# Image patches loaded by DMA straight into a double-buffered column layout, replacing the staging tile and the ScalarE regrouping copies

A Trainium2 kernel in raw Bass, reviewed for correctness before it was run.

## The reference

~~~python
import numpy as np
import jax
import jax.numpy as jnp
def _softmax(x, axis=-1):
    return jax.nn.softmax(x, axis=axis)
def _gelu(x):
    return jax.nn.gelu(x, approximate=True)
def _silu(x):
    return jax.nn.silu(x)
def _sigmoid(x):
    return jax.nn.sigmoid(x)
def _layernorm(x, axis=-1, eps=1e-05):
    m = jnp.mean(x, axis=axis, keepdims=True)
    v = jnp.var(x, axis=axis, keepdims=True)
    return (x - m) / jnp.sqrt(v + eps)
def _scatter_add(tgt, idx, src, axis=0):
    return tgt.at[idx].add(src)
def _segment_sum(src, seg, n):
    return jax.ops.segment_sum(src, seg, n)
kernel_name = 'mk_early_fusion_d1_tok_img1024_r4_eeb9f0'
def setup_inputs(seed: int=0):
    np.random.seed(seed)
    _w = jnp.asarray
    def _rec_inputs():
        import jax
        import jax.numpy as jnp
        _rk = jax.random.key(seed)
        x = -0.00016672 + 0.999947 * jax.random.normal(jax.random.fold_in(_rk, 1), (64, 3, 224, 224), jnp.float32)
        txt = -6.7295e-12 + 0.999995 * jax.random.normal(jax.random.fold_in(_rk, 2), (64, 77, 256), jnp.float32)
        return (x, txt)
    x, txt = _rec_inputs()
    def _L0_tok_setup():
        import jax, jax.numpy as jnp
        import numpy as np
        EPS = 1e-05
        PH = PW = 16
        def _layernorm(x, g, b):
            mu = jnp.mean(x, axis=-1, keepdims=True)
            var = jnp.mean(jnp.square(x - mu), axis=-1, keepdims=True)
            return (x - mu) * jax.lax.rsqrt(var + EPS) * g + b
        key = jax.random.key(seed)
        k1, k2 = jax.random.split(key)
        B, C, H, W_ = (64, 3, 96, 96)
        patch_dim, input_dim = (C * PH * PW, 256)
        img = jax.random.normal(k1, (B, C, H, W_), dtype=jnp.float32)
        W = jax.random.normal(k2, (patch_dim, input_dim), dtype=jnp.float32) * patch_dim ** (-0.5)
        return {'img': img, 'ln1_g': jnp.ones((patch_dim,), jnp.float32), 'ln1_b': jnp.zeros((patch_dim,), jnp.float32), 'W': W, 'b': jnp.zeros((input_dim,), jnp.float32), 'ln2_g': jnp.ones((input_dim,), jnp.float32), 'ln2_b': jnp.zeros((input_dim,), jnp.float32)}
    _L0_tok_all = _L0_tok_setup()
    _L0_tok_in = {k: v for k, v in _L0_tok_all.items() if k in ('ln1_g', 'ln1_b', 'W', 'b', 'ln2_g', 'ln2_b')}
    del _L0_tok_all
    def _L0_attn_setup():
        import jax, jax.numpy as jnp
        import numpy as np
        import math
        N, S, E, H = (4, 1024, 256, 16)
        D = E // H
        key = jax.random.key(seed)
        ks = jax.random.split(key, 9)
        w = 1.0 / math.sqrt(E)
        mk = lambda k, shape: jax.random.normal(k, shape, jnp.float32) * w
        return {'x': jax.random.normal(ks[0], (N, S, E), jnp.float32), 'Wq': mk(ks[1], (E, E)), 'bq': mk(ks[2], (E,)), 'Wk': mk(ks[3], (E, E)), 'bk': mk(ks[4], (E,)), 'Wv': mk(ks[5], (E, E)), 'bv': mk(ks[6], (E,)), 'Wo': mk(ks[7], (E, E)), 'bo': mk(ks[8], (E,))}
    _L0_attn_all = _L0_attn_setup()
    _L0_attn_in = {k: v for k, v in _L0_attn_all.items() if k in ('Wq', 'bq', 'Wk', 'bk', 'Wv', 'bv', 'Wo', 'bo')}
    del _L0_attn_all
    def _L0_ffn_setup():
        import jax, jax.numpy as jnp
        import numpy as np
        DIM = 256
        def _reference_tuple_inner(x, W_r, W_k, W_v, mu_r, mu_k):
            B, T, C = x.shape
            x_prev = jnp.concatenate([jnp.zeros((B, 1, C), x.dtype), x[:, :-1, :]], axis=1)
            xr = mu_r * x + (1.0 - mu_r) * x_prev
            xk = mu_k * x + (1.0 - mu_k) * x_prev
            r = jax.nn.sigmoid(jnp.einsum('btc,dc->btd', xr, W_r))
            k = jnp.einsum('btc,dc->btd', xk, W_k)
            k_act = jnp.square(jax.nn.relu(k))
            out = r * jnp.einsum('btc,dc->btd', k_act, W_v)
            new_state = x[:, -1, :]
            return (out, new_state)
        key = jax.random.key(seed)
        ks = jax.random.split(key, 6)
        B, T, C = (8, 512, DIM)
        x = jax.random.normal(ks[0], (B, T, C), dtype=jnp.float32)
        s = 1.0 / np.sqrt(C)
        W_r = jax.random.uniform(ks[1], (C, C), jnp.float32, -s, s)
        W_k = jax.random.uniform(ks[2], (C, C), jnp.float32, -s, s)
        W_v = jax.random.uniform(ks[3], (C, C), jnp.float32, -s, s)
        mu_r = jax.random.uniform(ks[4], (C,), jnp.float32)
        mu_k = jax.random.uniform(ks[5], (C,), jnp.float32)
        return {'x': x, 'W_r': W_r, 'W_k': W_k, 'W_v': W_v, 'mu_r': mu_r, 'mu_k': mu_k}
    _L0_ffn_all = _L0_ffn_setup()
    _L0_ffn_in = {k: v for k, v in _L0_ffn_all.items() if k in ('W_r', 'W_k', 'W_v', 'mu_r', 'mu_k')}
    del _L0_ffn_all
    return {'x': x, 'txt': txt, 'L0_tok_ln1_g': _L0_tok_in['ln1_g'], 'L0_tok_ln1_b': _L0_tok_in['ln1_b'], 'L0_tok_W': _L0_tok_in['W'], 'L0_tok_b': _L0_tok_in['b'], 'L0_tok_ln2_g': _L0_tok_in['ln2_g'], 'L0_tok_ln2_b': _L0_tok_in['ln2_b'], 'L0_attn_Wq': _L0_attn_in['Wq'], 'L0_attn_bq': _L0_attn_in['bq'], 'L0_attn_Wk': _L0_attn_in['Wk'], 'L0_attn_bk': _L0_attn_in['bk'], 'L0_attn_Wv': _L0_attn_in['Wv'], 'L0_attn_bv': _L0_attn_in['bv'], 'L0_attn_Wo': _L0_attn_in['Wo'], 'L0_attn_bo': _L0_attn_in['bo'], 'L0_ffn_W_r': _L0_ffn_in['W_r'], 'L0_ffn_W_k': _L0_ffn_in['W_k'], 'L0_ffn_W_v': _L0_ffn_in['W_v'], 'L0_ffn_mu_r': _L0_ffn_in['mu_r'], 'L0_ffn_mu_k': _L0_ffn_in['mu_k']}
def reference(x, txt, L0_tok_ln1_g, L0_tok_ln1_b, L0_tok_W, L0_tok_b, L0_tok_ln2_g, L0_tok_ln2_b, L0_attn_Wq, L0_attn_bq, L0_attn_Wk, L0_attn_bk, L0_attn_Wv, L0_attn_bv, L0_attn_Wo, L0_attn_bo, L0_ffn_W_r, L0_ffn_W_k, L0_ffn_W_v, L0_ffn_mu_r, L0_ffn_mu_k):
    import jax
    import jax.numpy as jnp
    def _L0_tok_ref(img, ln1_g, ln1_b, W, b, ln2_g, ln2_b):
        import jax, jax.numpy as jnp
        import numpy as np
        EPS = 1e-05
        PH = PW = 16
        def _layernorm(x, g, b):
            mu = jnp.mean(x, axis=-1, keepdims=True)
            var = jnp.mean(jnp.square(x - mu), axis=-1, keepdims=True)
            return (x - mu) * jax.lax.rsqrt(var + EPS) * g + b
        B, C, H, Wd = img.shape
        x = img.reshape(B, C, H // PH, PH, Wd // PW, PW)
        x = jnp.transpose(x, (0, 2, 4, 3, 5, 1))
        x = x.reshape(B, -1, PH * PW * C)
        x = _layernorm(x, ln1_g, ln1_b)
        x = jnp.einsum('bnd,de->bne', x, W) + b
        x = _layernorm(x, ln2_g, ln2_b)
        return x
    def _L0_attn_ref(x, Wq, bq, Wk, bk, Wv, bv, Wo, bo):
        import jax, jax.numpy as jnp
        import numpy as np
        import math
        N, S, E, H = (4, 1024, 256, 16)
        D = E // H
        n, s, e = x.shape
        h, d = (H, D)
        scale = 1.0 / math.sqrt(d)
        def proj(W, b):
            y = jnp.einsum('nse,fe->nsf', x, W) + b
            return y.reshape(n, s, h, d).transpose(0, 2, 1, 3)
        Q = proj(Wq, bq)
        K = proj(Wk, bk)
        V = proj(Wv, bv)
        scores = jnp.einsum('nqhd,nkhd->nhqk', Q, K) * scale
        attn = jax.nn.softmax(scores, axis=-1)
        out = jnp.einsum('nhql,nlhd->nqhd', attn, V)
        out = out.reshape(n, s, e)
        return jnp.einsum('nse,fe->nsf', out, Wo) + bo
    def _L0_ffn_ref(x, W_r, W_k, W_v, mu_r, mu_k):
        import jax, jax.numpy as jnp
        import numpy as np
        DIM = 256
        def _reference_tuple_inner(x, W_r, W_k, W_v, mu_r, mu_k):
            B, T, C = x.shape
            x_prev = jnp.concatenate([jnp.zeros((B, 1, C), x.dtype), x[:, :-1, :]], axis=1)
            xr = mu_r * x + (1.0 - mu_r) * x_prev
            xk = mu_k * x + (1.0 - mu_k) * x_prev
            r = jax.nn.sigmoid(jnp.einsum('btc,dc->btd', xr, W_r))
            k = jnp.einsum('btc,dc->btd', xk, W_k)
            k_act = jnp.square(jax.nn.relu(k))
            out = r * jnp.einsum('btc,dc->btd', k_act, W_v)
            new_state = x[:, -1, :]
            return (out, new_state)
        return _reference_tuple_inner(x, W_r, W_k, W_v, mu_r, mu_k)[0]
    h = _L0_tok_ref(x, L0_tok_ln1_g, L0_tok_ln1_b, L0_tok_W, L0_tok_b, L0_tok_ln2_g, L0_tok_ln2_b)
    h = jnp.concatenate([h, txt], axis=1)
    h = h + _L0_attn_ref(_layernorm(h, axis=-1), L0_attn_Wq, L0_attn_bq, L0_attn_Wk, L0_attn_bk, L0_attn_Wv, L0_attn_bv, L0_attn_Wo, L0_attn_bo)
    h = h + _L0_ffn_ref(_layernorm(h, axis=-1), L0_ffn_W_r, L0_ffn_W_k, L0_ffn_W_v, L0_ffn_mu_r, L0_ffn_mu_k)
    return h
_drawn_inputs = setup_inputs
def setup_inputs(seed=0):
    import zlib
    import numpy as np
    out = dict(_drawn_inputs(seed))
    spreads = {'L0_tok_ln1_g': (1.0, 0.2),
     'L0_tok_ln1_b': (0.0, 0.1),
     'L0_tok_b': (0.0, 0.1),
     'L0_tok_ln2_g': (1.0, 0.2),
     'L0_tok_ln2_b': (0.0, 0.1)}
    factors = {'L0_attn_bq': 3.132, 'L0_attn_bk': 2.919, 'L0_ffn_W_r': 2.736, 'L0_ffn_mu_r': 5.722}
    for name, (base, spread) in spreads.items():
        noise = np.random.default_rng([zlib.crc32(name.encode()), seed]).standard_normal(out[name].shape)
        drawn = base * np.exp(spread * noise) if base else spread * noise
        out[name] = jnp.asarray(drawn.astype(out[name].dtype))
    for name, factor in factors.items():
        out[name] = (out[name] * factor).astype(out[name].dtype)
    return out
~~~

## The kernel before

This version passed the check below.

Parts that the change does not touch are left out, as marked.

~~~python
from contextlib import ExitStack
import concourse.bass as bass
from concourse import mybir
F32 = mybir.dt.float32
F32R = mybir.dt.float32r
ALU = mybir.AluOpType
ACT = mybir.ActivationFunctionType
AX = mybir.AxisListType
IMAGES, CH, SIDE = 64, 3, 224
PS = 16
GRID = SIDE // PS
PATCHES = GRID * GRID
HALF = PS // 2
XROWS = 2 * CH * GRID
KCH = 2 * CH
PDIM = KCH * 128
TXT = 77
T = PATCHES + TXT
TP = T + 1
E = 256
HEADS, HD = 16, 16
TT = 91
TILES = T // TT
LASTP = PATCHES - 2 * TT
GT = 8
GROUPS = 36
TG = GT * GROUPS
ROWS = GROUPS // 4
PARTS = [(0, 12), (12, 24), (24, 36)]
OUTS = 4 + 3
AVW = GT * (HD + 1)
QKV = 3 * HD
NQ = HEADS * QKV // 2
EPS = 1e-5
SLOT = 82
AT = dict(
    load=349, xcols=[365, 409, 424], stats=[367, 368, 369, 370, 398, 412, 420], sums=439, x=[408, 423, 428],
    xh=[410, 428, 438], xl=[425, 434, 442], tok=[443, 445], yt=[448, 450], stat=444, statc=444, rstd1=452,
    txt=461, y=[452, 453, 454], yn=[453, 455, 456], st2=[454, 457, 458], mv2=460, rstd2=462, hg=[462, 463, 468],
    h=[466, 470, 471], st3=[469, 472, 473], mv3=475, rstd3=478, xn=[482, 483, 485], xt=[486, 487], xnh=[488, 489],
    xnl=[489, 490], hb=535, qkv=[492, 497, 499, 502, 503, 504], qb=[497, 498, 500, 505, 508, 509], qkv_out=[502,
    506, 514], qkv_in=[515, 519, 520], spread=[531, 533, 534, 540, 548, 550, 551, 552], s=[564, 567, 570],
    mx=[567, 574, 581], sub=[570, 577, 583], exp=[572, 583, 586], pt=[580, 588, 591], ptc=[587, 594, 600],
    av=[595, 599, 600], rec=[599, 601, 605], osb=[600, 604, 607], o_out=610, o_in=614, ont=[621, 622], onh=[623,
    625], onl=[628, 629], wo=[631, 639, 640], h2=[638, 643, 646], st4=[645, 647, 648], mv4=650, rstd4=655, z=[657,
    658, 662], zt=[664, 665], ztc=[666, 667], d=[669, 673], mix=[670, 676, 677, 679], mixh=[675, 677, 678, 690],
    mixl=[682, 683, 684, 694], k=[685, 686], kr=[691, 692], ksq=[697, 703], kah=[702, 709], kal=[705, 715],
    r=[702, 706, 724], rt=[706, 713, 725], val=[716, 723, 726], rv=[724, 739, 742], add=[736, 739, 777], out=[746,
    750, 790])
BANK = dict(
    x=[3, 0, 1], tok=[1, 3], stat=[4], y=[7, 4, 7], xt=[6, 2], qkv=[7, 1, 2, 7, 2, 5], s=[3, 4, 0], pt=[6, 7, 4],
    av=[3, 6, 7], ont=[2, 1], wo=[5, 4, 2], zt=[4, 1], k=[5, 2], r=[4, 4, 7], val=[0, 1, 5])
XCUT = [(0, 5), (5, 10), (10, 14)]
# ... lines 54 to 59 left out
class Signal:
    def __init__(self, ctx, nc, name, per, primed=False, unit=1):
        self.sem = ctx.enter_context(nc.semaphore(name))
        self.per, self.unit = per * unit, unit
        self.base = 2 * self.per if primed else 0
    def wait(self, eng, n, count):
        eng.wait_ge(self.sem, n * self.per + (self.base + count * self.unit))
    def done(self, ins):
        ins.then_inc(self.sem, self.unit)
        return ins
def fusion_kernel(nc, x, txt, ln1_g, ln1_b, tok_w, tok_b, ln2_g, ln2_b, wq, bq, wk, bk, wv, bv, wo, bo,
                  w_r, w_k, w_v, mu_r, mu_k, out):
    with ExitStack() as ctx:
        def sb(name, shape, dt=F32):
            return ctx.enter_context(nc.sbuf_tensor(name, shape, dt))
        def sig(name, per, primed=False, unit=1):
            return Signal(ctx, nc, name, per, primed, unit)
        ident = sb("ident", [128, 128])
        ones = sb("ones", [128, 128])
        rowmask = sb("rowmask", [XROWS, GRID])
        tokmask = sb("tokmask", [128, GT])
        g2b, b2b, c0b, bob = (sb(n, [128, E]) for n in ("g2b", "b2b", "c0b", "bob"))
        bqkv = sb("bqkv", [128, HEADS, QKV])
        mus = sb("mus", [128, 2, 2])
        small = sb("small", [128, 16])
        epst, minus, powt = (small[:, k:k + TILES] for k in (0, 4, 8))
        wtok = sb("wtok", [128, 2, KCH, E], F32R)
        wqkv = sb("wqkv", [128, 2, 2, HEADS * QKV], F32R)
        wmat = {n: sb(n, [128, 2, 2, E], F32R) for n in ("woT", "wrT", "wkfT", "wvfT")}
        xim = sb("xim", [XROWS, HALF * SIDE])
        xcols = sb("xcols", [XROWS, GRID * 128])
        xst = sb("xst", [XROWS, GRID, 6])
        xs = sb("xs", [XROWS, 2, GRID])
        xtmp = sb("xtmp", [XROWS, 2, GRID])
        xspread = sb("xspread", [XROWS, 2, GRID, GRID])
        xT = sb("xT", [128, 2, KCH * GRID, GRID], F32R)
        stat1 = sb("stat1", [TT, TILES, 2])
        var1 = sb("var1", [TT, 2, TILES])
        rstd1 = sb("rstd1", [TT, TILES])
        yT = sb("yT", [128, 2, PATCHES])
        bn2, bn3, bn4 = (sb(n, [TT, TILES, 6]) for n in ("bn2", "bn3", "bn4"))
        mv2, mv3, mv4 = (sb(n, [TT, TILES, 2]) for n in ("mv2", "mv3", "mv4"))
        ve2, ve3, ve4 = (sb(n, [TT, TILES]) for n in ("ve2", "ve3", "ve4"))
        rs2, rs3, rs4 = (sb(n, [TT, TILES]) for n in ("rs2", "rs3", "rs4"))
        nm3, nm4 = (sb(n, [TT, TILES]) for n in ("nm3", "nm4"))
        yxn = sb("yxn", [TT, TILES, E])
# ... lines 106 to 127 left out
        r = sb("r", [TT, TILES, E])
        rv = sb("rv", [TT, TILES, E])
        def bank(name):
            return ctx.enter_context(nc.psum_tensor(name, [128, 512], F32))
        banks = [bank(f"bank{i}") for i in range(8)]
        qkv_dram = nc.dram_tensor("qkv_dram", (TG, HEADS, QKV), F32, kind="Internal").ap()
        o_dram = nc.dram_tensor("o_dram", (HEADS, T, HD), F32, kind="Internal").ap()
        raw_in = ctx.enter_context(nc.semaphore("raw_in"))
        prep_pe = ctx.enter_context(nc.semaphore("prep_pe"))
        prep_dve = ctx.enter_context(nc.semaphore("prep_dve"))
        prep_pool = ctx.enter_context(nc.semaphore("prep_pool"))
        ready = ctx.enter_context(nc.semaphore("ready"))
        settled = ctx.enter_context(nc.semaphore("settled"))
        def settle(eng):
            eng.sem_inc(settled, 1)
        x_in = sig("x_in", 2, unit=16)
        txt_in = sig("txt_in", 1, unit=16)
        x_stats = sig("x_stats", 1, True)
        sums_pool = sig("sums_pool", 8, True)
        x_cols = sig("x_cols", 3, True)
        x_tr = sig("x_tr", 3, True)
        x_hi = sig("x_hi", 3)
        x_lo = sig("x_lo", 3)
        stat_pe = sig("stat_pe", 1, True)
        stat_sb = sig("stat_sb", 2)
        rstd1_pool = sig("rstd1_pool", 5, True)
        tok_pe = sig("tok_pe", 2, True)
        yT_sb = sig("yT_sb", 2)
        y_pe = sig("y_pe", 3, True)
        y_sb = sig("y_sb", 3, True)
        st2 = sig("st2", 3)
        mv2_sb = sig("mv2_sb", 3)
        rs2_pool = sig("rs2_pool", 2, True)
        hg = sig("hg", 3)
        h_sb = sig("h_sb", 3, True)
# ... lines 163 to 170 left out
        qkv_sb = sig("qkv_sb", 6, True)
        qkv_out = [sig(f"qkv_out{c}", 1, True, unit=16) for c in range(TILES)]
        qkv_in = sig("qkv_in", 3, True, unit=16)
        hb_sb = sig("hb_sb", 1, True)
        kvb_sb = sig("kvb_sb", 8, True)
# ... lines 176 to 183 left out
        o_sb = sig("o_sb", 3, True)
        o_out = sig("o_out", OUTS, True, unit=16)
        on_in = sig("on_in", 1, True, unit=16)
        on_pe = sig("on_pe", 2, True)
        on_hi = sig("on_hi", 2)
# ... lines 189 to 213 left out
        READ = dict(x=x_lo, tok=yT_sb, stat=stat_sb, y=y_sb, xt=xn_lo, qkv=qkv_sb, s=s_sub, pt=pt_sb, av=o_sb,
# ... lines 215 to 217 left out
        JOBS = sorted(((kind, j) for kind in BANK for j in range(len(BANK[kind]))), key=lambda job: step_of(*job) % SLOT)
# ... lines 219 to 222 left out
        FIRST = max(offsets) // SLOT + 1
        LAST = IMAGES + min(offsets) // SLOT
        LAST -= (LAST - FIRST) % 2
        END = IMAGES + max(offsets) // SLOT
# ... lines 227 to 239 left out
        WEIGHTS = [wq, wk, wv, wo, w_r, w_k, w_v]
        rawsq = flat[:, 3584:3584 + 7 * 2 * E].rearrange("p (n a e) -> p n a e", n=7, a=2)
        DVE_TOK = KCH + 1 + KCH + 1 + KCH + 2
        RAWS = 4 + 2 + 7 + 2 + 7 + 1
        @block.sync
        def _(sp):
            with nc.allow_non_contiguous_dma(reason="small vectors, once"):
                for c in range(2):
                    sp.dma_start(lnt[:, 3 * c:3 * c + 3], ln1_g[384 * c:384 * c + 384].rearrange("(p c) -> p c", c=CH)).then_inc(raw_in, 16)
                    sp.dma_start(lnt[:, 6 + 3 * c:9 + 3 * c], ln1_b[384 * c:384 * c + 384].rearrange("(p c) -> p c", c=CH)).then_inc(raw_in, 16)
                for s, v in ((0, mu_k), (1, mu_r)):
                    sp.dma_start(mus[:, s, :], v.rearrange("(k p) -> p k", p=128)).then_inc(raw_in, 16)
                for dst, v in ((g2b[:, :], ln2_g), (b2b[:, :], ln2_b), (c0b[:, :], tok_b), (bob[:, :], bo),
                               (bnat[:, 0, :], bq), (bnat[:, 1, :], bk), (bnat[:, 2, :], bv)):
                    sp.dma_start(dst, v.rearrange("(a e) -> a e", a=1).broadcast_to((128, E))).then_inc(raw_in, 16)
            for half in range(2):
                sp.dma_start(raw[:, 3 * half:3 * half + 3, :],
                             tok_w[384 * half:384 * half + 384, :].rearrange("(p c) e -> p c e", c=CH)).then_inc(raw_in, 16)
            for n, w in enumerate(WEIGHTS):
                sp.dma_start(rawsq[:, n, :, :], w.rearrange("(a p) e -> p a e", p=128)).then_inc(raw_in, 16)
            sp.wait_ge(prep_pool, 1)
            sp.dma_start(qkv_dram[T:TG, :, :].rearrange("t i j -> t (i j)"), qkvt[0:TG - T, 0, :]).then_inc(raw_in, 16)
            def after(signal, n, count):
                signal.wait(sp, n, count)
                settle(sp)
            def body(slot, par):
                for s in range(SLOT):
                    for n, p in images(slot, par, s, AT["load"]):
                        after(x_cols, n - 1, 3)
                        after(x_stats, n - 1, 1)
                        for half in range(2):
                            src = x[bass.ds(n, 1), :, :, :].rearrange("b c (i r) w -> (b c i) (r w)", r=PS)
                            x_in.done(sp.dma_start(xim[half * 42:half * 42 + 42, :],
                                                   src[:, half * HALF * SIDE:(half + 1) * HALF * SIDE]))
                    for n, p in images(slot, par, s, AT["txt"]):
                        after(hb_sb, n - 1, 1)
                        after(xn_sb, n - 1, 3)
                        txt_in.done(sp.dma_start(h[LASTP:TT, 2, :], txt[bass.ds(n, 1), :, :].rearrange("b t e -> (b t) e")))
                    for c in range(TILES):
                        for n, p in images(slot, par, s, AT["qkv_out"][c]):
                            after(qkv_sb, n, 2 * c + 2)
                            if c == 0:
                                after(qkv_in, n - 1, 3)
                            qkv_out[c].done(sp.dma_start(qkv_dram[TT * c:TT * c + TT, :, :].rearrange("t i j -> t (i j)"), qkvt[:, c, :]))
                    for c in range(TILES):
                        for n, p in images(slot, par, s, AT["qkv_in"][c]):
                            g0, g1 = TT * c // GT, TT * (c + 1) // GT if c < 2 else GROUPS
                            after(qkv_out[c], n, 1)
                            if c == 0:
                                after(kvb_sb, n - 1, 8)
                                after(s_pe, n - 1, 3)
                            qkv_in.done(sp.dma_start(qkv[:, g0:g1, :], qkv_dram[GT * g0:GT * g1, :, :].rearrange("(g t) i j -> (t i) g j", t=GT)))
                    for n, p in images(slot, par, s, AT["o_out"]):
                        after(o_sb, n, 3)
                        after(on_in, n - 1, 1)
                        full = T // (4 * GT)
                        dst = o_dram[:, 0:4 * GT * full, :].rearrange("q (b j t) d -> q j b (t d)", b=full, j=4)
                        for j in range(4):
                            o_out.done(sp.dma_start(dst[:, j, :, :], osb[32 * j:32 * j + HEADS, 0:full, :]))
                        for j in range(OUTS - 4):
                            t0 = GT * (4 * full + j)
                            t1 = min(t0 + GT, T)
                            o_out.done(sp.dma_start(o_dram[:, t0:t1, :].rearrange("q t d -> q (t d)"),
                                                    osb[32 * j:32 * j + HEADS, full, 0:HD * (t1 - t0)]))
                    for n, p in images(slot, par, s, AT["o_in"]):
                        after(o_out, n, OUTS)
                        after(on_pe, n - 1, 2)
                        rows = o_dram.rearrange("q t d -> (q t d)").rearrange("(c p e) -> p c e", c=TILES, e=E)
                        on_in.done(sp.dma_start(on[:, :, :], rows))
                    for c in range(TILES):
                        for n, p in images(slot, par, s, AT["out"][c]):
                            after(out_sb, n, c + 1)
                            if c == 0:
                                after(out_dma, n - 1, 3)
                            o = out[bass.ds(n, 1), :, :].rearrange("b t e -> (b t) e")
                            out_dma.done(sp.dma_start(o[TT * c:TT * c + TT, :], h2[:, p, c, :]))
            slots(sp, body)
            out_dma.wait(sp, IMAGES - 1, 3)
            qkv_in.wait(sp, IMAGES - 1, 3)
            on_in.wait(sp, IMAGES - 1, 1)
        @block.gpsimd
        def _(pool):
# ... lines 322 to 360 left out
            def body(slot, par):
                for s in range(SLOT):
                    for n, p in images(slot, par, s, AT["sums"]):
                        me, mo, ve, vo = (xst[:, :, k] for k in (1, 4, 2, 5))
                        x_stats.wait(pool, n, 1)
                        stat_pe.wait(pool, n - 1, 1)
                        sums_pool.done(nc.gpsimd.tensor_tensor(xs[:, 0, :], me, mo, ALU.add))
# ... lines 368 to 440 left out
        def _(dve):
            V = nc.vector
# ... lines 443 to 480 left out
            for n in range(3):
                src = bnat[:, n, :].rearrange("p (h d) -> p d h", d=HD) if n < 2 else bnat[:, n, :].rearrange("p (h d) -> p h d", d=HD)
                c = prep(V.tensor_scalar(bqkv[:, :, HD * n:HD * n + HD], src, HD ** -0.5 if n == 0 else 1.0, None, ALU.mult))
            dve.wait_ge(prep_dve, c)
            dve.wait_ge(prep_pool, 22)
# ... lines 486 to 492 left out
            def body(slot, par):
                for s in range(SLOT):
# ... lines 495 to 505 left out
                                                       mx[:, GT * r0:GT * r1].unsqueeze(2).broadcast_to((128, GT * (r1 - r0), HD)), ALU.subtract))
                        val = place("av", part)[:, 0:GT * (r1 - r0) * (HD + 1)].rearrange("p (t d) -> p t d", d=HD + 1)
                        for n, p in images(slot, par, s, AT["rec"][part]):
                            av_pe.wait(dve, n, part + 1)
                            rsum_sb.done(V.reciprocal(rsum[:, GT * r0:GT * r1].unsqueeze(2), val[:, :, HD:HD + 1]))
                        for n, p in images(slot, par, s, AT["osb"][part]):
                            av_pe.wait(dve, n, part + 1)
                            rsum_sb.wait(dve, n, part + 1)
                            o_out.wait(dve, n - 1, OUTS)
                            o_sb.done(V.tensor_tensor(osb[:, r0:r1, :].rearrange("p b (t d) -> p (b t) d", d=HD),
                                                      val[:, :, 0:HD],
                                                      rsum[:, GT * r0:GT * r1].unsqueeze(2).broadcast_to((128, GT * (r1 - r0), HD)), ALU.mult))
                    for k in range(7):
                        for n, p in images(slot, par, s, AT["stats"][k]):
                            if k == 0:
                                x_in.wait(dve, n, 2)
                                sums_pool.wait(dve, n - 1, 4)
                            for w in (2 * k, 2 * k + 1):
                                last = V.bn_stats(xst[:, w, :], xim[:, :].rearrange("p (r w) -> p r w", w=SIDE)[:, :, PS * w:PS * w + PS])
                            if k == 6:
                                x_stats.done(last)
                    for job, (w0, w1) in enumerate(XCUT):
                        for n, p in images(slot, par, s, AT["xl"][job]):
                            x_hi.wait(dve, n, job + 1)
                            src = place("x", job)[:, 0:XROWS * (w1 - w0)].rearrange("p (w j) -> p j w", j=XROWS)
                            x_lo.done(V.tensor_tensor(xT[:, 1, :, w0:w1], src, xT[:, 0, :, w0:w1].bitcast(F32), ALU.subtract))
                    for n, p in images(slot, par, s, AT["statc"]):
                        stat_pe.wait(dve, n, 1)
                        rstd1_pool.wait(dve, n - 1, 5)
                        src = place("stat", 0)
                        stat_sb.done(V.tensor_copy(stat1[:, 0:2, :], src[0:TT, 0:4].rearrange("p (c s) -> p c s", s=2)))
                        stat_sb.done(V.tensor_copy(stat1[0:LASTP, 2, :], src[0:LASTP, 4:6]))
                    for c in range(TILES):
                        rows = TT if c < 2 else LASTP
# ... lines 540 to 545 left out
                        for n, p in images(slot, par, s, AT["st2"][c]):
                            y_sb.wait(dve, n, c + 1)
                            st2.done(V.bn_stats(bn2[0:rows, c, :], yxn[0:rows, c, :]))
                        for n, p in images(slot, par, s, AT["mv2"]):
                            rs2_pool.wait(dve, n - 1, 2)
# ... lines 551 to 576 left out
                    for job in range(6):
                        for n, p in images(slot, par, s, AT["qb"][job]):
                            c, half = job // 2, job % 2
                            qkv_pe.wait(dve, n, job + 1)
                            if half == 0:
                                qkv_out[c].wait(dve, n - 1, 1)
# ... lines 583 to 588 left out
                    for c in range(TILES):
# ... lines 590 to 595 left out
                        for n, p in images(slot, par, s, AT["st4"][c]):
                            h2_sb.wait(dve, n, c + 1)
                            st4.done(V.bn_stats(bn4[:, c, :], h2[:, p, c, :]))
                        for n, p in images(slot, par, s, AT["mv4"]):
                            rs4_pool.wait(dve, n - 1, 4)
# ... lines 601 to 617 left out
        def _(act):
            A = nc.scalar
            act.wait_ge(ready, 1)
            def body(slot, par):
                for s in range(SLOT):
                    for t in range(GT):
                        for n, p in images(slot, par, s, AT["spread"][t]):
                            if t == 0:
                                qkv_in.wait(act, n, 3)
                                av_pe.wait(act, n - 1, 3)
                            kvb_sb.done(A.activation(kvb[:, :, t, 0:2 * HD], qkv[:, :, HD:QKV], ACT.Copy, scale=tokmask[:, t:t + 1]))
                    for part, (g0, g1) in enumerate(PARTS):
                        r0, r1 = g0 // 4, g1 // 4
                        for n, p in images(slot, par, s, AT["exp"][part]):
                            s_sub.wait(act, n, part + 1)
                            p_exp.done(A.activation(probs[:, r0:r1, :, :], probs[:, r0:r1, :, :], ACT.Exp))
                        for n, p in images(slot, par, s, AT["ptc"][part]):
                            pt_pe.wait(act, n, part + 1)
                            av_pe.wait(act, n - 1, part + 1)
                            pt_sb.done(A.activation(probsT[:, r0:r1, :], place("pt", part)[:, 0:128 * (r1 - r0)], ACT.Copy))
                    for job, (w0, w1) in enumerate(XCUT):
                        for n, p in images(slot, par, s, AT["xcols"][job]):
                            if job == 0:
                                x_in.wait(act, n, 2)
                                x_tr.wait(act, n - 1, 3)
                            x_cols.done(A.activation(
                                xcols[:, 128 * w0:128 * w1].rearrange("p (w r q) -> p w r q", r=HALF, q=PS),
                                xim[:, :].rearrange("p (r w q) -> p w r q", r=HALF, q=PS)[:, w0:w1, :, :], ACT.Copy))
                        for n, p in images(slot, par, s, AT["xh"][job]):
                            x_tr.wait(act, n, job + 1)
                            if job == 0:
                                tok_pe.wait(act, n - 1, 2)
                            src = place("x", job)[:, 0:XROWS * (w1 - w0)].rearrange("p (w j) -> p j w", j=XROWS)
                            x_hi.done(A.activation(xT[:, 0, :, w0:w1], src, ACT.Copy))
                    for m in range(2):
                        for n, p in images(slot, par, s, AT["yt"][m]):
                            tok_pe.wait(act, n, m + 1)
                            y_pe.wait(act, n - 1, 3)
                            yT_sb.done(A.activation(yT[:, m, :], place("tok", m)[:, 0:PATCHES], ACT.Copy))
                    for c in range(TILES):
                        for n, p in images(slot, par, s, AT["xn"][c]):
                            rs3_pool.wait(act, n, 4)
                            st2.wait(act, n, 3)
# ... lines 661 to 664 left out
                    for k in range(2):
                        for n, p in images(slot, par, s, AT["xnh"][k]):
                            xn_pe.wait(act, n, k + 1)
                            qkv_pe.wait(act, n - 1, 6)
                            xn_hi.done(A.activation(xnT[:, 0, k, 0:T], place("xt", k)[:, 0:T], ACT.Copy))
                    for k in range(2):
                        for n, p in images(slot, par, s, AT["onh"][k]):
                            on_pe.wait(act, n, k + 1)
                            wo_pe.wait(act, n - 1, 3)
                            on_hi.done(A.activation(onT[:, 0, k, 0:T], place("ont", k)[:, 0:T], ACT.Copy))
                    for c in range(TILES):
                        for n, p in images(slot, par, s, AT["z"][c]):
# ... lines 677 to 679 left out
                    for k in range(2):
                        for n, p in images(slot, par, s, AT["ztc"][k]):
                            z_pe.wait(act, n, k + 1)
                            mix_sb.wait(act, n - 1, 4)
                            zT_sb.done(A.activation(zT[:, k, 1:TP], place("zt", k)[:, 0:T], ACT.Copy))
                    for j in range(4):
                        for n, p in images(slot, par, s, AT["mixh"][j]):
# ... lines 687 to 706 left out
        def _(pe):
# ... lines 708 to 713 left out
            def turn(slot, kind, j):
                same = [job for job in JOBS if BANK[job[0]][job[1]] == BANK[kind][j]]
                at = same.index((kind, j)) - 1
                while True:
# ... lines 718 to 721 left out
                    if not isinstance(slot, int) or 0 <= n < IMAGES:
                        return READ[kind].wait(pe, n, 2 if kind == "stat" else j + 1)
                    if slot < 0:
                        return
                    at -= 1
            pe.wait_ge(raw_in, RAWS * 16)
            pe.wait_ge(prep_pool, 6)
            pe.wait_ge(prep_dve, KCH)
            for ch in range(KCH):
                last = mm(banks[0][:, 0:E], c0rep[:, ch, :], raw[:, ch, :], start=ch == 0, stop=ch == KCH - 1)
            last.then_inc(prep_pe, 1)
            pe.wait_ge(prep_dve, 2 * KCH + 1)
            for ch in range(KCH):
                last = mm(banks[2][:, 0:E], ones[:, :], raw[:, ch, :], start=ch == 0, stop=ch == KCH - 1)
            last.then_inc(prep_pe, 1)
            for n in range(len(WEIGHTS)):
                if n >= 2:
                    pe.wait_ge(prep_dve, DVE_TOK + 4 * (n - 1))
                for k in range(2):
                    for a in range(2):
                        last = tr(banks[n % 2][:, E * k + 128 * a:E * k + 128 * a + 128], rawsq[:, n, a, 128 * k:128 * k + 128], ident[:, :])
                last.then_inc(prep_pe, 1)
            pe.wait_ge(ready, 1)
            def body(slot, par):
                for s in range(SLOT):
                    for part, (g0, g1) in enumerate(PARTS):
                        for n, p in images(slot, par, s, AT["s"][part]):
                            if part == 0:
                                kvb_sb.wait(pe, n, 8)
                            turn(slot, "s", part)
                            for g in range(g0, g1):
                                row, j = (g - g0) // 4, g % 4
                                last = mm(place("s", part)[32 * j:32 * j + 32, 128 * row:128 * row + 128], qkv[:, g, 0:2 * HD],
                                          kvb[:, g, :, 0:HD], start=True, stop=True)
                            s_pe.done(last)
                        for n, p in images(slot, par, s, AT["pt"][part]):
                            p_exp.wait(pe, n, part + 1)
                            turn(slot, "pt", part)
                            for row in range((g1 - g0) // 4):
                                last = tr(place("pt", part)[:, 128 * row:128 * row + 128],
                                          probs[:, g0 // 4 + row, :, :].rearrange("p t k -> p (t k)"), ident[:, :])
                            pt_pe.done(last)
                        for n, p in images(slot, par, s, AT["av"][part]):
                            pt_sb.wait(pe, n, part + 1)
                            turn(slot, "av", part)
                            for g in range(g0, g1):
                                row, j = (g - g0) // 4, g % 4
                                last = mm(place("av", part)[32 * j:32 * j + 32, AVW * row:AVW * row + AVW], probsT[:, g // 4, 32 * j:32 * j + 32],
                                          kvb[:, g, :, HD:2 * HD + 1], start=True, stop=True)
                            av_pe.done(last)
                    for job, (w0, w1) in enumerate(XCUT):
                        for n, p in images(slot, par, s, AT["x"][job]):
                            x_cols.wait(pe, n, job + 1)
                            turn(slot, "x", job)
                            for w in range(w0, w1):
                                last = tr(place("x", job)[:, XROWS * (w - w0):XROWS * (w - w0) + XROWS],
                                          xcols[:, 128 * w:128 * w + 128], ident[0:XROWS, 0:XROWS])
                            x_tr.done(last)
                    for m in range(2):
                        for n, p in images(slot, par, s, AT["tok"][m]):
                            x_lo.wait(pe, n, 3)
                            turn(slot, "tok", m)
                            terms = [(a, b, ch) for ch in range(KCH) for a, b in ((0, 0), (0, 1), (1, 0))]
                            for t, (a, b, ch) in enumerate(terms):
                                last = mm(place("tok", m)[:, 0:PATCHES], wtok[:, a, ch, 128 * m:128 * m + 128],
                                          xT[:, b, GRID * ch:GRID * ch + GRID, :], start=t == 0, stop=t == len(terms) - 1)
                            tok_pe.done(last)
                    for n, p in images(slot, par, s, AT["stat"]):
                        turn(slot, "stat", 0)
                        sums_pool.wait(pe, n, 8)
                        for c in range(TILES):
                            rows = TT if c < 2 else LASTP
                            for v in range(2):
                                last = mm(place("stat", 0)[0:rows, 2 * c + v:2 * c + v + 1],
                                          xspread[:, v, :, :].rearrange("p i w -> p (i w)")[:, TT * c:TT * c + rows],
                                          ones[0:XROWS, 0:1], start=True, stop=True)
                        stat_pe.done(last)
                    for c in range(TILES):
                        rows = TT if c < 2 else LASTP
                        for n, p in images(slot, par, s, AT["y"][c]):
                            yT_sb.wait(pe, n, 2)
                            turn(slot, "y", c)
                            for m in range(2):
                                last = tr(place("y", c)[0:rows, 128 * m:128 * m + 128], yT[:, m, TT * c:TT * c + rows], ident[:, :])
                            y_pe.done(last)
                    for k in range(2):
                        for n, p in images(slot, par, s, AT["xt"][k]):
                            xn_sb.wait(pe, n, 3)
                            turn(slot, "xt", k)
                            for c in range(TILES):
                                last = tr(place("xt", k)[:, TT * c:TT * c + TT], yxn[:, c, 128 * k:128 * k + 128], ident[0:TT, 0:TT])
                            xn_pe.done(last)
                    for job in range(6):
                        for n, p in images(slot, par, s, AT["qkv"][job]):
                            c, half = job // 2, job % 2
                            xn_lo.wait(pe, n, 2)
                            turn(slot, "qkv", job)
                            qkv_pe.done(product(place("qkv", job)[0:TT, 0:NQ], lambda a, k: xnT[:, a, k, TT * c:TT * c + TT],
                                                lambda b, k: wqkv[:, b, k, NQ * half:NQ * half + NQ]))
                    for k in range(2):
                        for n, p in images(slot, par, s, AT["ont"][k]):
                            on_in.wait(pe, n, 1)
                            turn(slot, "ont", k)
                            for c in range(TILES):
                                last = tr(place("ont", k)[:, TT * c:TT * c + TT], on[:, c, 128 * k:128 * k + 128], ident[0:TT, 0:TT])
                            on_pe.done(last)
                    for c in range(TILES):
                        for n, p in images(slot, par, s, AT["wo"][c]):
                            on_lo.wait(pe, n, 2)
                            turn(slot, "wo", c)
                            wo_pe.done(product(place("wo", c)[0:TT, 0:E], lambda a, k: onT[:, a, k, TT * c:TT * c + TT],
                                               lambda b, k: wmat["woT"][:, b, k, :]))
                    for k in range(2):
                        for n, p in images(slot, par, s, AT["zt"][k]):
                            z_sb.wait(pe, n, 3)
                            turn(slot, "zt", k)
                            for c in range(TILES):
                                last = tr(place("zt", k)[:, TT * c:TT * c + TT], z[:, c, 128 * k:128 * k + 128], ident[0:TT, 0:TT])
                            z_pe.done(last)
                    for m in range(2):
                        for n, p in images(slot, par, s, AT["k"][m]):
                            mix_lo.wait(pe, n, 2)
                            turn(slot, "k", m)
                            k_pe.done(product(place("k", m)[:, 0:TP], lambda a, k: wmat["wkfT"][:, a, k, 128 * m:128 * m + 128],
                                              lambda b, k: mixp[:, 0, b, k, :]))
                    for c in range(TILES):
                        for n, p in images(slot, par, s, AT["r"][c]):
                            mix_lo.wait(pe, n, 4)
                            turn(slot, "r", c)
                            r_pe.done(product(place("r", c)[0:TT, 0:E], lambda a, k: mixp[:, 1, a, k, TT * c:TT * c + TT],
                                              lambda b, k: wmat["wrT"][:, b, k, :]))
                        for n, p in images(slot, par, s, AT["val"][c]):
                            ka_lo.wait(pe, n, 2)
                            turn(slot, "val", c)
                            val_pe.done(product(place("val", c)[0:TT, 0:E], lambda a, k: kaT[:, a, k, TT * c:TT * c + TT],
                                                lambda b, k: wmat["wvfT"][:, b, k, :]))
            slots(pe, body)
INPUTS = ["x", "txt", "L0_tok_ln1_g", "L0_tok_ln1_b", "L0_tok_W", "L0_tok_b", "L0_tok_ln2_g", "L0_tok_ln2_b",
          "L0_attn_Wq", "L0_attn_bq", "L0_attn_Wk", "L0_attn_bk", "L0_attn_Wv", "L0_attn_bv", "L0_attn_Wo",
          "L0_attn_bo", "L0_ffn_W_r", "L0_ffn_W_k", "L0_ffn_W_v", "L0_ffn_mu_r", "L0_ffn_mu_k"]
def kernel(**inputs):
# ... lines 863 to 867 left out
    for name in INPUTS:
        a = np.ascontiguousarray(inputs[name])
        arrays[f"in_{name}"] = a
        args.append(nc.dram_tensor(f"in_{name}", a.shape, mybir.dt.from_np(a.dtype), kind="ExternalInput").ap())
    args.append(nc.dram_tensor("out", (IMAGES, T, E), F32, kind="ExternalOutput").ap())
# ... lines 873 to 875 left out
~~~

## The change

The kernel used to load each image into `xim` in row order, and ScalarE then copied it into `xcols` grouped by patch column. The change lets sixteen DMAs per image write the patch-column layout directly, so `xim`, the `x_cols` signal and three ScalarE copies per image go away. `xcols` gains a parity dimension so that one image can be loaded while the previous one is still being read. VectorE statistics and TensorE transposes now both read `xcols[:, p, w, :]` once `x_in` reports the whole load.

~~~diff
--- before.py
+++ after.py
@@ -33,9 +33,9 @@
 NQ = HEADS * QKV // 2
 EPS = 1e-5
 SLOT = 82
 AT = dict(
-    load=349, xcols=[365, 409, 424], stats=[367, 368, 369, 370, 398, 412, 420], sums=439, x=[408, 423, 428],
+    load=349, stats=[367, 368, 369, 370, 398, 412, 420], sums=439, x=[408, 423, 428],
     xh=[410, 428, 438], xl=[425, 434, 442], tok=[443, 445], yt=[448, 450], stat=444, statc=444, rstd1=452,
     txt=461, y=[452, 453, 454], yn=[453, 455, 456], st2=[454, 457, 458], mv2=460, rstd2=462, hg=[462, 463, 468],
     h=[466, 470, 471], st3=[469, 472, 473], mv3=475, rstd3=478, xn=[482, 483, 485], xt=[486, 487], xnh=[488, 489],
     xnl=[489, 490], hb=535, qkv=[492, 497, 499, 502, 503, 504], qb=[497, 498, 500, 505, 508, 509], qkv_out=[502,
@@ -85,10 +85,9 @@
         epst, minus, powt = (small[:, k:k + TILES] for k in (0, 4, 8))
         wtok = sb("wtok", [128, 2, KCH, E], F32R)
         wqkv = sb("wqkv", [128, 2, 2, HEADS * QKV], F32R)
         wmat = {n: sb(n, [128, 2, 2, E], F32R) for n in ("woT", "wrT", "wkfT", "wvfT")}
-        xim = sb("xim", [XROWS, HALF * SIDE])
-        xcols = sb("xcols", [XROWS, GRID * 128])
+        xcols = sb("xcols", [XROWS, 2, GRID, 128])
         xst = sb("xst", [XROWS, GRID, 6])
         xs = sb("xs", [XROWS, 2, GRID])
         xtmp = sb("xtmp", [XROWS, 2, GRID])
         xspread = sb("xspread", [XROWS, 2, GRID, GRID])
@@ -139,13 +138,12 @@
         ready = ctx.enter_context(nc.semaphore("ready"))
         settled = ctx.enter_context(nc.semaphore("settled"))
         def settle(eng):
             eng.sem_inc(settled, 1)
-        x_in = sig("x_in", 2, unit=16)
+        x_in = sig("x_in", 2 * HALF, unit=16)
         txt_in = sig("txt_in", 1, unit=16)
         x_stats = sig("x_stats", 1, True)
         sums_pool = sig("sums_pool", 8, True)
-        x_cols = sig("x_cols", 3, True)
         x_tr = sig("x_tr", 3, True)
         x_hi = sig("x_hi", 3)
         x_lo = sig("x_lo", 3)
         stat_pe = sig("stat_pe", 1, True)
@@ -264,14 +262,15 @@
                 settle(sp)
             def body(slot, par):
                 for s in range(SLOT):
                     for n, p in images(slot, par, s, AT["load"]):
-                        after(x_cols, n - 1, 3)
-                        after(x_stats, n - 1, 1)
+                        after(x_tr, n - 2, 3)
+                        after(x_stats, n - 2, 1)
                         for half in range(2):
-                            src = x[bass.ds(n, 1), :, :, :].rearrange("b c (i r) w -> (b c i) (r w)", r=PS)
-                            x_in.done(sp.dma_start(xim[half * 42:half * 42 + 42, :],
-                                                   src[:, half * HALF * SIDE:(half + 1) * HALF * SIDE]))
+                            src = x[bass.ds(n, 1), :, :, :].rearrange("b c (i r) (w q) -> (b c i) w r q", r=PS, q=PS)
+                            for r in range(HALF):
+                                x_in.done(sp.dma_start(xcols[half * 42:half * 42 + 42, p, :, PS * r:PS * r + PS],
+                                                       src[:, :, half * HALF + r, :]))
                     for n, p in images(slot, par, s, AT["txt"]):
                         after(hb_sb, n - 1, 1)
                         after(xn_sb, n - 1, 3)
                         txt_in.done(sp.dma_start(h[LASTP:TT, 2, :], txt[bass.ds(n, 1), :, :].rearrange("b t e -> (b t) e")))
@@ -517,12 +516,12 @@
                                                       rsum[:, GT * r0:GT * r1].unsqueeze(2).broadcast_to((128, GT * (r1 - r0), HD)), ALU.mult))
                     for k in range(7):
                         for n, p in images(slot, par, s, AT["stats"][k]):
                             if k == 0:
-                                x_in.wait(dve, n, 2)
+                                x_in.wait(dve, n, 2 * HALF)
                                 sums_pool.wait(dve, n - 1, 4)
                             for w in (2 * k, 2 * k + 1):
-                                last = V.bn_stats(xst[:, w, :], xim[:, :].rearrange("p (r w) -> p r w", w=SIDE)[:, :, PS * w:PS * w + PS])
+                                last = V.bn_stats(xst[:, w, :], xcols[:, p, w, :])
                             if k == 6:
                                 x_stats.done(last)
                     for job, (w0, w1) in enumerate(XCUT):
                         for n, p in images(slot, par, s, AT["xl"][job]):
@@ -635,15 +634,8 @@
                             pt_pe.wait(act, n, part + 1)
                             av_pe.wait(act, n - 1, part + 1)
                             pt_sb.done(A.activation(probsT[:, r0:r1, :], place("pt", part)[:, 0:128 * (r1 - r0)], ACT.Copy))
                     for job, (w0, w1) in enumerate(XCUT):
-                        for n, p in images(slot, par, s, AT["xcols"][job]):
-                            if job == 0:
-                                x_in.wait(act, n, 2)
-                                x_tr.wait(act, n - 1, 3)
-                            x_cols.done(A.activation(
-                                xcols[:, 128 * w0:128 * w1].rearrange("p (w r q) -> p w r q", r=HALF, q=PS),
-                                xim[:, :].rearrange("p (r w q) -> p w r q", r=HALF, q=PS)[:, w0:w1, :, :], ACT.Copy))
                         for n, p in images(slot, par, s, AT["xh"][job]):
                             x_tr.wait(act, n, job + 1)
                             if job == 0:
                                 tok_pe.wait(act, n - 1, 2)
@@ -770,13 +762,13 @@
                                           kvb[:, g, :, HD:2 * HD + 1], start=True, stop=True)
                             av_pe.done(last)
                     for job, (w0, w1) in enumerate(XCUT):
                         for n, p in images(slot, par, s, AT["x"][job]):
-                            x_cols.wait(pe, n, job + 1)
+                            x_in.wait(pe, n, 2 * HALF)
                             turn(slot, "x", job)
                             for w in range(w0, w1):
                                 last = tr(place("x", job)[:, XROWS * (w - w0):XROWS * (w - w0) + XROWS],
-                                          xcols[:, 128 * w:128 * w + 128], ident[0:XROWS, 0:XROWS])
+                                          xcols[:, p, w, :], ident[0:XROWS, 0:XROWS])
                             x_tr.done(last)
                     for m in range(2):
                         for n, p in images(slot, par, s, AT["tok"][m]):
                             x_lo.wait(pe, n, 3)
~~~

## The check

The check is the build for the chip, then a run in the instruction-level simulator with its race detector on. The run must end, and the outputs must be finite and agree with the reference within bounds. The ways it can end:

A. it passes
B. a data race: two accesses to the same memory (SBUF, PSUM or DRAM) that nothing orders, a PSUM bank conflict among them
C. a semaphore race: a wait that different increments can meet, or an increment or clear that is not ordered with a wait and can change what the wait sees
D. deadlock or hang: instructions wait on each other for ever, whether the build finds the cycle, the simulator stops, or the run times out
E. NaN or inf turns up in an output or on the way
F. wrong values: finite, but they differ from the reference by more than the check allows
G. a read of memory that was never written or still holds another tile's data, or an access out of bounds
H. the build refuses the kernel: no space, an operand or instruction that the hardware rules do not allow, or a check of the builder such as low-precision accumulation
I. the chip stops the program with an error

## The review, before the run

**Layout.** The old path put `x[c, 16i + 8*half + r, 16w + q]` at partition `42*half + 14c + i`, column `128w + 16r + q`. The new source view `(b c i) w r q`, sliced at `half * HALF + r`, has shape [42, 14, 16]. It lands in `xcols[..., p, :, PS*r:PS*r+PS]`, also [42, 14, 16], at the same place. The `(b c i)` merge is legal, since the channel stride 50176 equals 14 × 3584. `bn_stats` sees the same 128 values in the same order, and the transposes get the same [84, 128] operand. All 84 × 14 × 128 elements are written before use.

**Space and DMA rules.** Dropping `xim` frees 7168 bytes per partition and doubling `xcols` adds 7168. Each DMA has a contiguous last dimension of 64 bytes and 588 runs, far under the descriptor limit. Short runs are slow, not illegal.

**Reuse of `xcols[:, p]`.** Readers are VectorE (`x_stats`) and TensorE (`x_tr`). The load waits `after(x_tr, n - 2, 3)` and `after(x_stats, n - 2, 1)`. `x_tr` has base 6, so the thresholds are 3, 6, 9 for n = 0, 1, 2. The first two are met by priming and the third by all of image 0's transposes. `x_stats` gives 1, 2, 3. Write-after-read is sound for two buffers.

**Counts on `x_in`.** Sixteen DMAs at 16 each make 256 per image, which matches `sig("x_in", 2 * HALF, unit=16)` and both waits. The final value is 16384. No deadlock follows, because every wait has its producers earlier in the schedule.

**Sharing of `x_in` between images.** This deserves the least trust. Previously, load n waited for `x_cols` and `x_stats` of image n − 1. Both follow the completed load n − 1, so two loads never shared the semaphore in flight. The new waits concern image n − 2 and say nothing about load n − 1.

In the steady state another path closes the gap. Load n+1 sits at slot n+5, s = 21. SyncE issues `qkv_out[0]` of image n − 1 earlier in that slot (502 = 6·82 + 10, s = 10), after `after(qkv_sb, n, 2 * c + 2)`. VectorE produces that count at `qb[1]` (498, s = 6). In program order this follows `stats[0]` of image n (367, slot n+4, s = 39), which waited for all of `x_in` for n. For n ≥ 1, load n+1 therefore follows the completion of load n.

For n = 0 the path would need image −1, which does not exist. Load 0 is at slot 4, s = 21, and load 1 is at slot 5, s = 21. The next SyncE work is `txt` for image 0 at slot 5, s = 51, and `qkv_out` begins in slot 6. Load 1's own waits, 6 on `x_tr` and 2 on `x_stats`, are met by priming. Nothing visible puts load 1 after the completion of load 0, so 32 DMAs may be outstanding on one semaphore.

VectorE's `x_in.wait(dve, n, 2 * HALF)` and TensorE's matching wait then ask for 256 out of a possible 512. Increments from image 1 can supply part of that while a DMA of image 0 is still landing. The Trainium skill's page on DMA bandwidth and descriptors says completion is not FIFO per issuing engine and warns about two in-flight DMAs sharing one semaphore. Sharing a queue is thus no defence.

The rest of the kernel avoids this: `qkv_out` has a separate signal per tile, and SyncE waits `after(out_dma, n - 1, 3)` before the next group although `h2` has two copies. The ambiguous wait should be reported before any value is compared. A data race on `xcols[:, 0]` is the same fault seen from the memory side.

**Safe elsewhere.** After a job of kind `x` in a bank, `turn` still waits on `x_lo`. The minimum and maximum schedule offsets, 349 and 790, are unchanged. ScalarE's `xh` still waits for `x_tr`.

Chances: A 14%, B 9%, C 70%, D 2%, E 0.5%, F 1%, G 1%, H 2%, I 0.5%.

Forecast: C.

## The result

The version failed with a semaphore race.

~~~text
SemaphoreRace: DVE (I-2016) waits for semaphore $106 x_in >= 256, which can be met by SP (I-80) (incremented it to 16), SP (I-81) (incremented it to 32), SP (I-82) (incremented it to 48), SP (I-83) (incremented it to 64), SP (I-84) (incremented it to 80), SP (I-85) (incremented it to 96), SP (I-86) (incremented it to 112), SP (I-87) (incremented it to 128), SP (I-88) (incremented it to 144), SP (I-89) (incremented it to 160), SP (I-90) (incremented it to 176), SP (I-91) (incremented it to 192), SP (I-92) (incremented it to 208), SP (I-93) (incremented it to 224), SP (I-94) (incremented it to 240), SP (I-95) (incremented it to 256) and also by SP (I-100) (incremented it to 272), SP (I-101) (incremented it to 288), SP (I-102) (incremented it to 304), SP (I-103) (incremented it to 320), SP (I-104) (incremented it to 336), SP (I-105) (incremented it to 352), SP (I-106) (incremented it to 368), SP (I-107) (incremented it to 384), SP (I-108) (incremented it to 400), SP (I-109) (incremented it to 416), SP (I-110) (incremented it to 432), SP (I-111) (incremented it to 448), SP (I-112) (incremented it to 464), SP (I-113) (incremented it to 480), SP (I-114) (incremented it to 496), SP (I-115) (incremented it to 512): on hardware the wait may pass after either.
~~~

## The repair

A later version passed the same check. Against the failing version:

~~~diff
--- before.py
+++ after.py
@@ -133,19 +133,19 @@
         o_dram = nc.dram_tensor("o_dram", (HEADS, T, HD), F32, kind="Internal").ap()
         raw_in = ctx.enter_context(nc.semaphore("raw_in"))
         prep_pe = ctx.enter_context(nc.semaphore("prep_pe"))
         prep_dve = ctx.enter_context(nc.semaphore("prep_dve"))
         prep_pool = ctx.enter_context(nc.semaphore("prep_pool"))
         ready = ctx.enter_context(nc.semaphore("ready"))
         settled = ctx.enter_context(nc.semaphore("settled"))
         def settle(eng):
             eng.sem_inc(settled, 1)
-        x_in = sig("x_in", 2 * HALF, unit=16)
+        x_in = sig("x_in", 2 * HALF, True, unit=16)
         txt_in = sig("txt_in", 1, unit=16)
         x_stats = sig("x_stats", 1, True)
         sums_pool = sig("sums_pool", 8, True)
         x_tr = sig("x_tr", 3, True)
         x_hi = sig("x_hi", 3)
         x_lo = sig("x_lo", 3)
         stat_pe = sig("stat_pe", 1, True)
         stat_sb = sig("stat_sb", 2)
         rstd1_pool = sig("rstd1_pool", 5, True)
@@ -257,18 +257,19 @@
                 sp.dma_start(rawsq[:, n, :, :], w.rearrange("(a p) e -> p a e", p=128)).then_inc(raw_in, 16)
             sp.wait_ge(prep_pool, 1)
             sp.dma_start(qkv_dram[T:TG, :, :].rearrange("t i j -> t (i j)"), qkvt[0:TG - T, 0, :]).then_inc(raw_in, 16)
             def after(signal, n, count):
                 signal.wait(sp, n, count)
                 settle(sp)
             def body(slot, par):
                 for s in range(SLOT):
                     for n, p in images(slot, par, s, AT["load"]):
+                        after(x_in, n - 1, 2 * HALF)
                         after(x_tr, n - 2, 3)
                         after(x_stats, n - 2, 1)
                         for half in range(2):
                             src = x[bass.ds(n, 1), :, :, :].rearrange("b c (i r) (w q) -> (b c i) w r q", r=PS, q=PS)
                             for r in range(HALF):
                                 x_in.done(sp.dma_start(xcols[half * 42:half * 42 + 42, p, :, PS * r:PS * r + PS],
                                                        src[:, :, half * HALF + r, :]))
                     for n, p in images(slot, par, s, AT["txt"]):
                         after(hb_sb, n - 1, 1)
~~~

## Which parts matter

Each of these was run through the same check:

- only the part of the repair at lines 142 to 142 (from `x_in = sig("x_in", 2 * HALF, unit=16)`) of the failing version: failed with a semaphore race ("SemaphoreRace: DVE (I-2017) waits for semaphore $106 x_in >= 768, which can be met by Pool (I-1040) (incremented it to 512), SP (I-80) (incremented it to 528), SP (I-81) (incremented it to 544), SP (I-82) (incremented it to 560), SP (I-83) (incremented it to 576), SP (I-84) (incremented it to 592), SP (I-85) (incremented it to 608), SP (I-86) (incremented it to 624), SP (I-87) (incremented it to 640), SP (I-88) (incremented it to 656), SP (I-89) (incremented it to 672), SP (I-90) (incremented it to 688), SP (I-91) (incremented it to 704), SP (I-92) (incr")
- only the part of the repair at lines 266 to 266 (from `after(x_tr, n - 2, 3)`) of the failing version: passed the check

## Why

**The fault.** One semaphore counts every image load, and the failing version lets the loads of images 0 and 1 be in flight together. `x_in = sig("x_in", 2 * HALF, unit=16)` gives 16 DMAs × 16 = 256 per image, unprimed. VectorE's `x_in.wait(dve, n, 2 * HALF)` for image 0 is therefore `x_in >= 256`, the wait in the message.

Before the change, load n waited on `after(x_cols, n - 1, 3)` and `after(x_stats, n - 1, 1)`. Both signals come from work that had already waited for the whole of load n − 1. Two loads could not overlap.

The new waits are `after(x_tr, n - 2, 3)` and `after(x_stats, n - 2, 1)`. They protect the buffer of parity `p`, but they say nothing about load n − 1. For load 1 the thresholds are −3 + 6 + 3 = 6 on `x_tr` and −1 + 2 + 1 = 2 on `x_stats`. Those equal the primed bases, so both waits pass without any work on image 0.

Load 0 sits at slot 4, s = 21 (349 = 4 · 82 + 21) and load 1 at slot 5, s = 21. SyncE has no other body work that could make it wait in between: `txt` for image 0 comes at slot 5, s = 51, and `qkv_out` only in slot 6.

The message shows exactly this. I-80 to I-95 are 16 increments, from 16 to 256, and I-100 to I-115 are 16 more, from 272 to 512. Nothing orders the second set after the completion of the first. The sum of 256 can thus be reached by part of load 0 plus part of load 1.

**The repair.** The line that removes the fault is `after(x_in, n - 1, 2 * HALF)` in the load block. For load 1, with `x_in` unprimed, it makes SyncE wait for 0 · 256 + 256 = 256 before it issues any DMA of image 1. All of load 0 has then landed, and no increment of image 1 can help to meet the wait for image 0.

The partial run decides this: that line alone passed. It is a cure, since it adds the missing order between the DMAs. It also keeps the two buffers, because load n + 1 may still run while image n is being read.

Priming `x_in` with `True` is not needed. Without it, load 0's new wait is −256 + 256 = 0, which is always met. Priming alone failed in the same way, with everything moved up by 512: Pool sets 512, and the wait becomes 0 + 512 + 256 = 768, again reported as a semaphore race; the printed message is cut off before it names the second group of increments. It matches the other signals waited on at `n - 1` (`qkv_in`, `on_in`), and that is all it does here.

**Not settled.** The message names only the pair of images 0 and 1. In later trips an indirect path seems to order the loads: SyncE waits on `qkv_sb` of image n − 1 before load n + 1, and VectorE has by then passed `stats[0]` of image n. Part of that path is in lines left out, and no run tests it by itself. TensorE's wait on `x_in` has the same threshold, but the message names only VectorE.

## On a chip

It could do harm on a chip: VectorE could compute statistics, or TensorE transpose, from image 0's half of `xcols` before all of image 0 had landed. This rests on the Trainium skill's page on DMA bandwidth and descriptors, which says that completion is not FIFO per issuing engine and reports stale data read when two DMAs in flight shared one semaphore. No chip run of this kernel is shown.

## The review in hindsight

The forecast was right, and so was the place. The deciding step was: "The new waits concern image n − 2 and say nothing about load n − 1." The review did not stop there. It looked for an indirect order through `qkv_out` and `qkv_sb`, found one for n ≥ 1, and then asked what that path needs when n = 0: "For n = 0 the path would need image −1, which does not exist."

It worked out that load 1's waits, 6 and 2, are met by priming, and predicted 256 out of a possible 512. The message gives 256 as the wait's threshold and 512 as the value after the last increment it names. It also separated write-after-read safety of the two buffers, which holds, from the count on the shared semaphore, which does not. The run shows no flaw that matters.

## What to carry to other kernels

When a buffer is doubled and its reuse wait moves from n − 1 to n − 2, check separately what orders the increments of the completion semaphore. The old wait may have been the only thing keeping two loads from sharing it. Work out the first trips with real numbers, because waits on primed signals can pass there and indirect orderings through earlier items may not yet exist. Check whether the issuer waits for the previous load's full count before issuing the next, or whether each load in flight has its own semaphore, and check the buffer's reuse waits as well. In this kernel priming alone shifted the numbers and still failed.
